# A change to a kernel

A Trainium2 kernel in Tile for eight cores. Each change is traced through the code before it is run; then its result is given, and at the end why.

## The inputs

From the reference program:

~~~python
kernel_name = 'mk_adaln_d1_jaxref_r8_442876'
~~~

The reference program's inputs, by name, type and shape, before any split over the cores:

~~~text
L0_attn_X: bfloat16 [4, 1024, 128]
L0_attn_Wq: bfloat16 [128, 128]
L0_attn_bq: bfloat16 [128]
L0_attn_Wk: bfloat16 [128, 128]
L0_attn_bk: bfloat16 [128]
L0_attn_Wv: bfloat16 [128, 128]
L0_attn_bv: bfloat16 [128]
L0_attn_Wo: bfloat16 [128, 128]
L0_attn_bo: bfloat16 [128]
L0_ffn_Wqkv: bfloat16 [6, 128, 3072]
L0_ffn_q_scale: bfloat16 [6, 64]
L0_ffn_k_scale: bfloat16 [6, 64]
L0_ffn_Wo: bfloat16 [6, 1024, 128]
L0_ffn_ln_g: bfloat16 [6, 128]
L0_ffn_ln_b: bfloat16 [6, 128]
L0_ffn_W1: bfloat16 [6, 128, 682]
L0_ffn_b1: bfloat16 [6, 682]
L0_ffn_W2: bfloat16 [6, 341, 128]
L0_ffn_b2: bfloat16 [6, 128]
L0_c: bfloat16 [4, 128]
L0_wmod: bfloat16 [128, 768]
~~~

## The kernel

This version passes the check below. Parts that the changes do not touch are left out, as marked.

~~~python
import numpy as np
import ml_dtypes
import concourse.bass as bass
from concourse import mybir
AF = mybir.ActivationFunctionType
ALU = mybir.AluOpType
bf = mybir.dt.bfloat16
f32 = mybir.dt.float32
T = 512
H = 34
W = H + T
NEG = -1e30
# ... lines 13 to 16 left out
def _tables():
    half = np.arange(0, 64, 2, dtype=np.float64)
    inv = 1.0 / 10000.0 ** (half / 64)
    base = (half + 0.4 * 64) / (1.4 * 64)
    t = np.arange(-H, T, dtype=np.float64)
    ang = inv[:, None] * t[None, :]
    sc = base[:, None] ** ((t[None, :] - 239.0) / 16.0)
    tabs = np.stack([np.cos(ang) * sc, np.sin(ang) * sc, np.cos(ang) / sc, np.sin(ang) / sc])
    tabs = np.tile(tabs, (1, 4, 1)).transpose(1, 0, 2)
    kk = (np.arange(128) % 64)[:, None]
    a = np.arange(96)[None, :]
    m = np.where((kk <= a) & (a <= kk + 32), 0.0, NEG)
    mask = m
    a = np.arange(33)[None, :]
# ... lines 31 to 49 stand in the diff
    b = ml_dtypes.bfloat16
# ... lines 51 to 57 stand in the diff
    nc = tc.nc
# ... lines 59 to 68 stand in the diff
    flag_d = nc.inline_tensor(flag_np, name="k_flag")
    X = ins["L0_attn_X"].rearrange("b s d -> (b s) d")
    with (
        tc.sbuf_pool(name="wts", bufs=1) as wp,
        tc.sbuf_pool(name="keep", bufs=1) as kp,
        tc.psum_pool(name="big", bufs=3) as big,
        tc.psum_pool(name="small", bufs=2) as small,
    ):
        def bigt(name):
            return big.tile([128, 2, 512], f32, name=name, tag="big")
        def smallt(name, shape=(128, 512), dt=f32):
            return small.tile(list(shape), dt, name=name, tag="small")
        A.preload_act_table_set(LN_SET)
        sp, gq = nc.sync, nc.gpsimd
        stream = tc.sbuf_pool(name="st2", bufs=2)
        s2 = stream.__enter__()
# ... lines 85 to 91 stand in the diff
        R = prep.tile([128, 128], bf, name="R")
        R2 = prep.tile([128, 128], bf, name="R2")
        c_b = prep.tile([128, 1], bf, name="c_b")
        ones32 = prep.tile([128, 32], bf, name="ones32")
        wpad = prep.tile([128, 2, 4, 4, 32], bf, name="wpad")
# ... lines 97 to 101 left out
        sp.dma_start(out=Xt[:, 0:4, :], in_=X[bass.ds(pid * 512, 512), :].rearrange("(p t) d -> p t d", t=4))
        nc.scalar.dma_start(out=cst[:, 0:128], in_=cst_d[:, 0:128])
        sp.dma_start(out=wmod[:], in_=ins["L0_wmod"][:, :])
        nc.scalar.dma_start(
            out=Xt[:, 4:8, :],
            in_=X[bass.ds((pid // 2) * 1024 + (1 - odd) * 512, 512), :].rearrange("(p t) d -> p t d", t=4),
        )
        for i, nm in ((1, "Wk"), (0, "Wq"), (2, "Wv"), (3, "Wo")):
            sp.dma_start(out=wat[:, i, :], in_=ins["L0_attn_" + nm][:, :])
        nc.scalar.dma_start(out=cst[:, 128:], in_=cst_d[:, 128:])
# ... lines 112 to 121 stand in the diff
            rows[name] = o
            o += n
            if n0 is None:
                return R[o - n : o, :]
            return R2[o - n - n0 : o - n0, :]
        b1 = ins["L0_ffn_b1"]
        for nm in ("bq", "bk"):
            src = ins["L0_attn_" + nm].rearrange("(u g e) -> u g e", u=4, g=4)
            gq.dma_start(out=put(nm, 4).rearrange("u (g e) -> u g e", g=4)[:, :, 0:8], in_=src)
        gq.dma_start(out=put("bo", 1), in_=ins["L0_attn_bo"].rearrange("(o d) -> o d", o=1))
        gq.dma_start(out=bv_row[:], in_=ins["L0_attn_bv"].rearrange("(o d) -> o d", o=1))
# ... lines 133 to 140 stand in the diff
        wo_all = wp.tile([128, 6, 8, 128], bf, name="wo_all")
        w1_all = wp.tile([128, 6, 682], bf, name="w1_all")
        w2_all = wp.tile([128, 6, 3, 128], bf, name="w2_all")
        wqk = []
        def load_wqk(l):
            t_ = wp.tile([128, 2048], bf, name="wstage", bufs=1)
            sp.dma_start(out=t_[:], in_=ins["L0_ffn_Wqkv"][l, :, 0:2048])
            t2_ = wp.tile([128, 2, 4, 2, 4, 32], bf, name="wqk", bufs=3)
# ... lines 149 to 154 left out
        sp.dma_start(out=w1_all[:], in_=ins["L0_ffn_W1"].rearrange("l d f -> d l f"))
        load_wqk(0)
        sp.dma_start(out=wv_all[:], in_=ins["L0_ffn_Wqkv"][:, :, 2048:3072].rearrange("l d f -> d l f"))
        sp.dma_start(out=wo_all[:], in_=ins["L0_ffn_Wo"].rearrange("l (c p) d -> p l c d", p=128))
        for l in range(6):
            sp.dma_start(out=w2_all[:, l, 0:2, :], in_=ins["L0_ffn_W2"][l, 0:256, :].rearrange("(c p) d -> p c d", p=128))
        sp.dma_start(out=w2_all[0:85, :, 2, :], in_=ins["L0_ffn_W2"][:, 256:341, :].rearrange("l p d -> p l d"))
        sp.dma_start(out=put("lng", 6), in_=ins["L0_ffn_ln_g"][:, :])
        sp.dma_start(out=put("lnb", 6), in_=ins["L0_ffn_ln_b"][:, :])
        sp.dma_start(out=put("b2", 6), in_=ins["L0_ffn_b2"][:, :])
        for nm, src in (("qs", "L0_ffn_q_scale"), ("ks", "L0_ffn_k_scale")):
            for ab in range(2):
                dst = put(f"{nm}{ab}", 6)
                for g in range(4):
                    sp.dma_start(out=dst[:, 32 * g : 32 * g + 32], in_=ins[src][:, 32 * ab : 32 * ab + 32])
        for c in range(3):
            for nm, off in (("b1a", 0), ("b1g", 341)):
                n = min(128, 341 - c * 128)
                sp.dma_start(out=put(f"{nm}{c}", 6)[:, 0:n], in_=b1[:, off + c * 128 : off + c * 128 + n])
# ... lines 174 to 176 left out
        eps = kp.tile([128, 1], f32, name="eps")
# ... lines 178 to 182 left out
        def token_norm(m):
            ks = slice(4 * m, 4 * m + 4)
# ... lines 185 to 188 left out
            A.activation(rs[:, ks], mv[:, ks, 1], AF.Ln, bias=eps[:])
            A.activation(rs[:, ks], rs[:, ks], AF.Exp, scale=-0.5)
            for k in range(4 * m, 4 * m + 4):
                V.tensor_scalar(xn[:, k, :], Xt[:, k, :], mv[:, k, 0:1], rs[:, k : k + 1], op0=ALU.subtract, op1=ALU.mult)
        vec = kp.tile([128, nrows], f32, name="vec")
# ... lines 194 to 199 left out
        ones1 = kp.tile([1, 128], bf, name="ones1")
        V.memset(ones1[:], 1.0)
        nqs = kp.tile([128, 12], f32, name="nqs")
        def modulation(mp, c_col, wmod_, mod_):
            e_ = mp.tile([128, 1], f32, name="e_")
            A.activation(e_[:], c_col, AF.Exp, scale=-1.0)
# ... lines 206 to 217 left out
            V.tensor_reduce(mod_[:], ps[:], op=ALU.add, axis=mybir.AxisListType.X)
# ... lines 219 to 221 left out
            ab_ = mp.tile([128, 2], f32, name="ab")
# ... lines 223 to 228 left out
        mod = kp.tile([128, 6], f32, name="mod")
        gabo = kp.tile([128, 1], f32, name="gabo")
        modulation(prep, c_b[:], wmod, mod)
        token_norm(0)
        ps = smallt("ps_vec0", (128, 128), bf)
# ... lines 234 to 237 left out
        X1 = kp.tile([128, T], f32, name="X1res")
        rall = kp.tile([128, 6 * 64], f32, name="rall")
        rng_a = kp.tile([128, 2, 3, 2], f32, name="rng_a")
        with tc.sbuf_pool(name="att", bufs=1) as ap, tc.sbuf_pool(name="attp", bufs=4) as app:
# ... lines 242 to 270 left out
            def proj_k(u, m):
                ps = smallt("ps_k")
                PE.matmul(ps[:], wpad[:, 1, u].rearrange("d g e -> d (g e)"), hT[:, 512 * m : 512 * m + 512], start=True, stop=True)
                if u == m == 0:
                    A.activation(KT[:, u, 512 * m : 512 * m + 512], ps[:], AF.Identity, bias=vcol("bk", u))
# ... lines 276 to 288 left out
            def busy(ps, n, cols=512):
                for _ in range(n):
                    PE.matmul(ps, ident, cst[:, 0:cols], start=True, stop=True, skip_group_check=True)
            def scores(h, u, kp_):
                sc = [bigt("sca"), bigt("scb")]
                for kk in range(2):
                    kb = 2 * kp_ + kk
                    for g in range(4):
                        r0 = slice(32 * g, 32 * g + 8)
                        PE.matmul(
                            sc[g // 2][:, g % 2, 256 * kk : 256 * kk + 256],
                            KT[r0, u, 128 * kb : 128 * kb + 128], QT[r0, u, 256 * h : 256 * h + 256],
                            start=True, stop=True, tile_position=(32 * g, 0), skip_group_check=True,
                        )
                for i in range(2):
                    p_ = app.tile([128, 2, 512], bf, name="pm", bufs=6)
                    A.activation(p_[:], sc[i][:], AF.Exp, scale=1.0 / float(np.sqrt(8.0)))
                    pm[h, u, kp_, i] = p_
            def values(h, u, kp_):
                if kp_ == 0:
                    acc[h, u] = smallt("acc", (128, 2, 256))
                for kk in range(2):
                    kb = 2 * kp_ + kk
                    for what in range(2):
                        for g in range(4):
                            PE.matmul(
                                acc[h, u][32 * g : 32 * g + 32, what, :], ones32[:] if what else VA[:, kb, 4 * u + g, :],
                                pm[h, u, kp_, g // 2][:, g % 2, 256 * kk : 256 * kk + 256],
                                start=(kb == 0 and what == 0), stop=(kb == 7), tile_position=(0, 32 * g), skip_group_check=True,
                            )
# ... lines 319 to 341 left out
            def out_b(h):
# ... lines 343 to 348 left out
                else:
                    A.activation(sq0[:, hs], xc[:, hs], AF.Square)
            def out_c(h):
                hs = slice(256 * h, 256 * h + 256)
                ps = smallt("ps_var0", (128, 256))
                PE.matmul(ps[:], mean_w, sq0[:, hs], start=True, stop=True)
                A.activation(lv[:, hs], ps[:], AF.Ln, bias=eps[:])
                A.activation(lv[:, hs], lv[:, hs], AF.Exp, scale=-0.5)
# ... lines 357 to 365 left out
                else:
                    A.copy(xs[64:128, H + 257 : H + T], x[64:128, 256 : T - 1])
            def tables(l):
                TC = TCs[l] = s2.tile([128, 2, 2, W], bf, name="TC")
                TS = TSs[l] = s2.tile([128, 2, 2, W], bf, name="TS")
# ... lines 371 to 376 left out
            every = [kp.tile([128, 8, H], bf, name=f"every{i}") for i in range(2)]
# ... lines 378 to 383 left out
            vt = kp.tile([128, 8, 8, 66], bf, name="V0")
            vh = kp.tile([128, 8, 66], bf, name="VH0")
            flag64 = kp.tile([128, 64], bf, name="flag64")
            with tc.manual_schedule(engines={mybir.EngineType.PE, mybir.EngineType.Activation}):
# ... lines 388 to 392 left out
                scores(*steps[0])
                recs = {}
                for k, (h, u, k_) in enumerate(steps):
                    if k + 1 < 32:
                        scores(*steps[k + 1])
# ... lines 398 to 400 left out
                    values(h, u, k_)
# ... lines 402 to 416 left out
                    if k == 11:
# ... lines 418 to 420 left out
                        lnb_b = kp.tile([128, 6], bf, name="lnb_b")
# ... lines 422 to 457 left out
        with (
            tc.sbuf_pool(name="wk", bufs=3) as wk,
            tc.sbuf_pool(name="wk1", bufs=1) as w1p,
        ):
# ... lines 462 to 470 left out
            def layer(l, x, xs, ev):
# ... lines 472 to 478 left out
                sqs = {}
# ... lines 480 to 482 left out
                def unit(u, w):
                    ps = bigt("ps_qk")
                    busy(ps[:, 0, :], 1)
                    for ab in range(2):
                        PE.matmul(ps[:, ab, :], wview(w, u, ab), xm, start=True, stop=True)
                    e = Es[u, w] = wk.tile([128, 2, 512], bf, name="E", bufs=6)
                    A.copy(e[:], ps[:])
                def square(u, w):
                    e = Es[u, w]
                    sq = sqs[u, w] = wk.tile([128, 2, 512], bf, name="sq", bufs=4)
                    if u in (1, 3):
                        A.activation(sq[:], e[:], AF.Square)
                    else:
                        (V if u == 0 else G).tensor_tensor(sq[:], e[:], e[:], op=ALU.mult)
                t2p = {}
                def rope_pool(w):
                    t2 = t2p[w] = wk.tile([128, 2, 512], bf, name="t2p", bufs=2)
                    for ab in range(2):
                        G.tensor_tensor(t2[:, ab, :], Es[3, w][:, 1 - ab, :], TS[:, w, ab, H:W], op=ALU.mult)
                def rope(u, w):
                    e = Es.pop((u, w))
                    t1 = wk.tile([128, 2, 512], bf, name="t1", tag="t1", bufs=2)
# ... lines 505 to 507 left out
                    else:
                        t2 = wk.tile([128, 2, 512], bf, name="t2", bufs=2)
# ... lines 510 to 512 left out
                def vproj(j):
                    ps = smallt("ps_vj")
                    c0 = 1 if j < 0 else H + 64 * j
                    wv = wv_all[:, l].rearrange("d (a s f) -> d a s f", a=2, s=2)
                    for s in range(2):
                        PE.matmul(ps[64 * s : 64 * s + 64, :], xs[:, c0 : c0 + 64], wv[:, :, s, :], start=True, stop=True, tile_position=(0, 64 * s))
                    pv3 = ps[:].rearrange("p (h d) -> p h d", h=8)
                    if j < 0:
                        A.mul(vh[:, :, 0:64], pv3, flag[:])
# ... lines 522 to 552 stand in the diff
                        nbs = nbss.pop((pp, s))
                        for w in range(2):
                            d_ = dest(u, w)
                            V.tensor_tensor(d_, d_, nbs[:, w : w + 1, :].to_broadcast([128, 2, 512]), op=ALU.mult)
                EH = wk.tile([128, 2, 4, 2, 33], bf, name="EH", bufs=1)
                def halo_unit():
                    psh = bigt("psh")
                    for w in range(2):
                        for u in range(4):
                            for ab in range(2):
                                PE.matmul(psh[:, w, 33 * (2 * u + ab) : 33 * (2 * u + ab) + 33], wview(w, u, ab), xs[:, 1:H], start=True, stop=True)
                    A.copy(EH[:].rearrange("p w u a f -> p w (u a f)"), psh[:, :, 0:264])
                    sqh = wk.tile([128, 2, 4, 2, 33], bf, name="sqh", bufs=1)
# ... lines 566 to 591 stand in the diff
                        G.tensor_tensor(EH[:, :, :, ab, :], EH[:, :, :, ab, :], nbhs[:], op=ALU.mult)
                    t1h = wk.tile([128, 2, 4, 2, 33], bf, name="t1h", bufs=1)
                    t2h = wk.tile([128, 2, 4, 2, 33], bf, name="t2h", bufs=1)
                    for w in range(2):
                        f = slice(32, 33) if w == 0 else slice(0, 33)
                        n = 1 if w == 0 else 33
                        tf = slice(1 + f.start, 1 + f.stop)
                        for ab in range(2):
                            G.tensor_tensor(
                                t1h[:, w, :, ab, f], EH[:, w, :, ab, f], TC[:, w, ab : ab + 1, tf].to_broadcast([128, 4, n]), op=ALU.mult
                            )
                            G.tensor_tensor(
                                t2h[:, w, :, ab, f], EH[:, w, :, 1 - ab, f], TS[:, w, ab : ab + 1, tf].to_broadcast([128, 4, n]), op=ALU.mult
                            )
                        dst = Q[:, :, :, 31:32] if w == 0 else KH[:, :, :, 0:33]
                        G.tensor_tensor(dst, t1h[:, w, :, :, f], t2h[:, w, :, :, f], op=ALU.add)
                def scores(pp, i, nbusy):
                    sc = [bigt("sc0"), bigt("sc1")]
                    busy(sc[0][:, 0, :], nbusy)
                    for c in range(4):
                        for g in range(4):
                            r0 = slice(32 * g, 32 * g + 32)
                            PE.matmul(
                                sc[g // 2][32 * c : 32 * c + 32, g % 2, 0:384].rearrange("p (j q) -> p j q", j=4), ident[r0, r0],
                                (mask if c % 2 == g % 2 else mask_r)[r0, :].unsqueeze(1).to_broadcast([32, 4, 96]),
                                start=True, stop=False, tile_position=(32 * g, 32 * c), skip_group_check=True,
                            )
                    for jj in range(4):
                        j = 4 * i + jj
                        n = 96 if j < 7 else 64
                        for ab in range(2):
                            for s in range(2):
                                for g in range(4):
                                    r0 = slice(32 * g, 32 * g + 32)
                                    PE.matmul(
                                        sc[g // 2][64 * s : 64 * s + 64, g % 2, 96 * jj : 96 * jj + n],
                                        K[r0, 2 * pp + s, ab, 64 * j : 64 * j + 64],
                                        Q[r0, 2 * pp + s, ab, 32 + 64 * j : 32 + 64 * j + n],
                                        start=False, stop=True, tile_position=(32 * g, 64 * s), skip_group_check=True,
                                    )
                    for gp in range(2):
                        p = wk.tile([128, 2, 4, 96], bf, name="P", bufs=8)
                        A.activation(p[:].rearrange("p i j q -> p i (j q)"), sc[gp][:, :, 0:384], AF.Exp, scale=8.0)
                        P[pp, i, gp] = p
                def pblk(pp, g, j):
                    return P[pp, j // 4, g // 2][:, g % 2, j % 4, :]
                PH = wk.tile([128, 4, 2, 33], bf, name="PH", bufs=2)
                def halo_scores(pp):
                    sc = [bigt("sch0"), bigt("sch1")]
                    for g in range(4):
                        PE.matmul(sc[g // 2][:, g % 2, 0:33], ident, mask_h[:, 0:33], start=True, stop=False, skip_group_check=True)
                    for ab in range(2):
                        for s in range(2):
                            for g in range(4):
                                r0 = slice(32 * g, 32 * g + 32)
                                PE.matmul(
                                    sc[g // 2][64 * s : 64 * s + 33, g % 2, 0:33],
                                    KH[r0, 2 * pp + s, ab, 0:33], Q[r0, 2 * pp + s, ab, 31:64],
                                    start=False, stop=True, tile_position=(32 * g, 64 * s), skip_group_check=True,
                                )
                    for gp in range(2):
                        A.activation(PH[:, 2 * gp : 2 * gp + 2, pp, :], sc[gp][:, :, 0:33], AF.Exp, scale=8.0)
                attns = {}
                def values(t, pp):
                    if pp == 0:
                        attns[t] = wk.tile([128, 16, 64], bf, name="attn", tag="attn", bufs=4)
                    pv = bigt("pv")
                    def mm(s, out, lt, rh, pos, start=False):
                        PE.matmul(out, lt, rh, start=start, stop=True, tile_position=pos, skip_group_check=True)
                    for s in range(2):
                        hs = slice(64 * s, 64 * s + 64)
                        mm(s, pv[:, s, 260:261], ident[hs, :], cst[hs, 0:1], (64 * s, 0), True)
                    for j, dq, q0, q1 in ((2 * t, 0, 0, 96), (2 * t + 1, 64, 0, 64), (2 * t - 1, 0, 64, 96)):
                        for g in range(4):
                            hh = 4 * pp + g
                            for s in range(2):
                                hs = slice(64 * s, 64 * s + 64)
                                out = pv[dq : dq + q1 - q0, s, 65 * g : 65 * g + 65]
                                if j < 0:
                                    hs = slice(64 * s, 64 * s + 33)
                                    mm(s, out, PH[hs, g, pp, 1:33], vh[hs, hh, 0:65], (64 * s, 0))
                                else:
                                    mm(s, out, pblk(pp, g, j)[hs, q0:q1], vt[hs, j, hh, 0:65], (64 * s, dq))
                    pv4 = pv[:, :, 0:260].rearrange("p s (g d) -> p s g d", g=4)
                    b0 = 64 * l + 16 * t + 8 * pp
                    rec = rall[:, b0 : b0 + 8].rearrange("p (s g) -> p s g", s=2)
                    V.reciprocal(rec, pv4[:, :, :, 64])
                    V.tensor_tensor(
                        attns[t][:, 8 * pp : 8 * pp + 8, :].rearrange("p (s g) d -> p s g d", s=2),
                        pv4[:, :, :, 0:64], rec.unsqueeze(3).to_broadcast([128, 2, 4, 64]), op=ALU.mult,
                    )
                def flip(t, pp):
                    ps = smallt("ps_at", (128, 4, 128), bf)
                    at = attns[t][:].rearrange("p h d -> p (h d)")
                    for c in range(4):
                        PE.transpose(ps[:, c, :], at[:, 512 * pp + 128 * c : 512 * pp + 128 * c + 128], ident)
                    A.copy(attnT[:, 4 * pp : 4 * pp + 4, 128 * t : 128 * t + 128], ps[:])
                x1 = s2.tile([128, T], f32, name="x1", bufs=1)
                xs2 = s2.tile([128, T], bf, name="xs2", bufs=1)
                def query_m1():
                    nh = bigt("nh")
                    for k2 in (0, 4):
                        for pp in range(2):
                            for g in range(4):
                                for s in range(2):
                                    h0 = 64 * s
                                    col = 2 * pp + g // 2
                                    q0 = 64 * (g % 2)
                                    p1 = PH[h0 : h0 + 33, g, pp, 0:1]
                                    lt = vh[h0 : h0 + 33, 4 * pp + g, 0:64] if k2 == 0 else flag64[h0 : h0 + 33, :]
                                    PE.matmul(nh[q0 : q0 + 64, s, k2 + col : k2 + col + 1], lt, p1, start=True, stop=True, tile_position=(h0, q0), skip_group_check=True)
                    rh = wk.tile([128, 2, 4], f32, name="rh", bufs=1)
                    V.tensor_scalar(rh[:], nh[:, :, 4:8], 1e-30, None, op0=ALU.max)
                    V.reciprocal(rh[:], rh[:])
                    aTh = wk.tile([128, 4, 2], bf, name="aTh", bufs=1)
                    V.tensor_tensor(aTh[:].rearrange("p c s -> p s c"), nh[:, :, 0:4], rh[:], op=ALU.mult)
                    return aTh
                def wo_m1(aTh):
                    ps = smallt("ps_wh", (128, 1))
                    for c in range(8):
                        pp, s, gg = c // 4, (c // 2) % 2, c % 2
                        PE.matmul(ps[:], wo_all[:, l, c, :], aTh[:, 2 * pp + gg, s : s + 1], start=(c == 0), stop=(c == 7))
# ... lines 714 to 719 left out
                def wo_half(hf):
                    c0, c1 = 256 * hf, 256 * hf + 256
                    ps = smallt("ps_wo", (128, 256))
                    for c in range(4, 8):
                        PE.matmul(ps[:], wo_all[:, l, c, :], attnT[:, c, c0:c1], start=(c == 4), stop=(c == 7))
                    V.tensor_tensor(x1[:, c0:c1], ps[:], x1[:, c0:c1], op=ALU.add)
                    d1 = min(c1, T - 1)
                    A.copy(xs2[64:128, c0 + 1 : d1 + 1], x1[64:128, c0:d1])
                    V.tensor_copy(xs2[0:64, c0:c1], x1[0:64, c0:c1])
                xnew = s2.tile([128, T], f32, name="x")
                xsn = s2.tile([128, W], bf, name="xs") if l < 5 else None
                hn = wk.tile([128, T], bf, name="hn", tag="hn", bufs=1)
                lnsq = wk.tile([128, T], bf, name="lnsq", tag="lnsq", bufs=1)
                lnv = wk.tile([128, T], f32, name="lnv", tag="lnv", bufs=1)
                def ln(hf):
                    hs = slice(256 * hf, 256 * hf + 256)
                    ps = smallt("ps_xc", (128, 256))
                    PE.matmul(ps[:], center, xs2[:, hs], start=True, stop=True)
                    A.activation(lnsq[:, hs], ps[:], AF.Square)
                    pv_ = bigt("ps_var")
                    busy(pv_[:, 0, :], 2)
                    PE.matmul(pv_[:, 0, 0:256], mean_w, lnsq[:, hs], start=True, stop=True)
                    A.activation(lnv[:, hs], pv_[:, 0, 0:256], AF.Ln, bias=eps[:])
                    A.activation(lnv[:, hs], lnv[:, hs], AF.Exp, scale=-0.5)
                    V.tensor_tensor(hn[:, hs], ps[:], lnv[:, hs], op=ALU.mult)
                def ff_up(hn):
                    us, pss = [], []
                    for c in range(3):
                        n = min(128, 341 - 128 * c)
                        ps = bigt("ps_f")
                        busy(ps[:, 0, :], 4 if c == 0 else 0)
# ... lines 751 to 753 left out
                        gl = wk.tile([128, T], bf, name="gl", bufs=3)
                        A.activation(gl[0:n, :], ps[0:n, 1, :], AF.Gelu, bias=vcol(f"b1g{c}", l)[0:n])
                        uu = wk.tile([128, T], bf, name="uu", bufs=3)
# ... lines 757 to 759 left out
                def ff_down(us):
                    ps = smallt("ps_w2")
                    busy(ps[:], 2)
# ... lines 763 to 773 left out
                    if l < 5:
                        A.copy(xsn[64:128, H + 1 : H + T], xnew[64:128, 0 : T - 1])
# ... lines 776 to 778 left out
                with tc.manual_schedule(engines={E_.PE, E_.Activation, E_.DVE}):
                    unit(0, 0)
                    square(0, 0)
                    unit(0, 1)
                    square(0, 1)
                    unit(1, 0)
                    unit(1, 1)
                    rope(0, 0)
                    square(1, 0)
                    unit(2, 0)
                    square(2, 0)
                    square(1, 1)
                    unit(2, 1)
                    square(2, 1)
                    rope(0, 1)
                    ss0 = norms(0)
                    sqh = halo_unit()
                    nn0 = norms2(ss0)
                    rope(1, 0)
                    unit(3, 0)
                    rope_pool(0)
                    vproj(1)
                    spread(0, nn0, 2)
                    rope(1, 1)
                    unit(3, 1)
                    rope_pool(1)
                    square(3, 0)
                    square(3, 1)
                    scale(0)
                    vproj(2)
                    vproj(3)
                    scores(0, 0, 0)
# ... lines 811 to 845 stand in the diff
                    aTh = query_m1()
                    flip(0, 1)
                    values(3, 1)
                    wo_m1(aTh)
                    wo_half(0)
                    flip(3, 1)
# ... lines 852 to 856 left out
                    A.preload_act_table_set("gelu_and_others")
                    us = ff_up(hn)
                    if l < 5:
                        A.preload_act_table_set(LN_SET)
# ... lines 861 to 866 left out
            fin = wk.tile([128, 514], bf, name="fin", tag="attn", bufs=4)
            lo_, hi_ = float(2.0**-96), float(2.0**96)
            nr = 6 * 64
            ok = wk.tile([128, nr], f32, name="ok", tag="t1", bufs=2)
            V.tensor_scalar(ok[:], rall[:], lo_, None, op0=ALU.is_ge)
            V.scalar_tensor_tensor(ok[:], rall[:], hi_, ok[:], op0=ALU.is_le, op1=ALU.mult)
            okr = kp.tile([128, 2], f32, name="okr")
# ... lines 874 to 876 left out
            V.tensor_reduce(okr[:, 0:1], ok[:], op=ALU.min, axis=mybir.AxisListType.X)
            oka = kp.tile([128, 2, 3, 2], f32, name="oka")
            V.tensor_scalar(oka[:, :, :, 0:1], rng_a[:, :, :, 0:1], hi_, None, op0=ALU.is_le)
            V.tensor_scalar(oka[:, :, :, 1:2], rng_a[:, :, :, 1:2], lo_, None, op0=ALU.is_ge)
            V.tensor_reduce(okr[:, 1:2], oka[:], op=ALU.min, axis=mybir.AxisListType.XYZ)
            V.tensor_scalar(okr[:], okr[:], -1.0, 1.0, op0=ALU.mult, op1=ALU.add)
            V.tensor_tensor(fin[:, 512:514], okr[:], okr[:], op=ALU.max)
            y = wk.tile([128, T], bf, name="y", tag="attn", bufs=4)
# ... lines 885 to 890 left out
            allv = w1p.tile([128, 8, 514], bf, name="allv", tag="attnT")
            with tc.collective(replica_groups=GROUPS, shared_outs=[allv[:]], sems=1) as cc:
                cc.remote_dma_broadcast_einops(allv[:], fin[:], remote_sem=cc.sems[0], repeat="R p f -> S p R f")
                cc.wait_inc(cc.sems[0], 16, acquire=[allv[:]])
            nc.sync.dma_start(
# ... lines 896 to 902 stand in the diff
            V.tensor_scalar(bad_i[:], bad_f[:], 0.0, None, op0=ALU.is_gt)
        stream.__exit__(None, None, None)
        bad = nc.values_load(bad_i[0:1, 0:1], min_val=0, max_val=1)
        def ln_cols(pool, src, n, out_f32):
            xb = pool.tile([128, n], bf, name="ln_xb")
            V.tensor_copy(xb[:], src)
            pm_ = smallt("ln_mean", (128, n))
            PE.matmul(pm_[:], mean_w, xb[:], start=True, stop=True)
            V.tensor_tensor(out_f32, src, pm_[:], op=ALU.subtract)
            sq_ = pool.tile([128, n], bf, name="ln_sq")
            A.activation(sq_[:], out_f32, AF.Square)
            pv_ = smallt("ln_var", (128, n))
            PE.matmul(pv_[:], mean_w, sq_[:], start=True, stop=True)
            r_ = pool.tile([128, n], f32, name="ln_r")
            A.activation(r_[:], pv_[:], AF.Ln, bias=eps[:])
            A.activation(r_[:], r_[:], AF.Exp, scale=-0.5)
            V.tensor_tensor(out_f32, out_f32, r_[:], op=ALU.mult)
        def softmax_rows(pool, s_, n, scale, h, width):
            m_ = pool.tile([128, 1], f32, name="m_")
            V.tensor_reduce(m_[:], s_, op=ALU.max, axis=mybir.AxisListType.XY if n > 1 else mybir.AxisListType.X)
            V.tensor_scalar(m_[:], m_[:], -scale, None, op0=ALU.mult)
            p_ = pool.tile([128, width], bf, name="p_")
            A.activation(p_[:].rearrange("q (n k) -> q n k", n=n) if n > 1 else p_[:], s_, AF.Exp, bias=m_[:], scale=scale)
            return p_
        def again():
            with tc.sbuf_pool(name="again", bufs=1) as r1, tc.sbuf_pool(name="again2", bufs=2) as r2:
                slow = r1.tile([128, 448], bf, name="slow")
                sp.dma_start(out=slow[:], in_=slow_d[:, :])
                same = slow[:, 320:448]
                wat_ = r1.tile([128, 4, 128], bf, name="wat_")
                for i, nm in enumerate(("Wq", "Wk", "Wv", "Wo")):
                    sp.dma_start(out=wat_[:, i, :], in_=ins["L0_attn_" + nm][:, :])
                wmod_ = r1.tile([128, 768], bf, name="wmod_")
                sp.dma_start(out=wmod_[:], in_=ins["L0_wmod"][:, :])
                bvr = r1.tile([1, 128], bf, name="bvr")
                sp.dma_start(out=bvr[:], in_=ins["L0_attn_bv"].rearrange("(o d) -> o d", o=1))
# ... lines 939 to 986 left out
                with tc.For_i(0, 4, 1) as b:
                    sp.dma_start(out=c_b[:], in_=ins["L0_c"][bass.ds(b, 1), :].rearrange("o d -> d o"))
                    V.tensor_copy(c_f[:], c_b[:])
                    modulation(r1, c_f[:], wmod_, mod_)
                    sp.dma_start(out=Xt_[:], in_=X[bass.ds(b * 1024, 1024), :].rearrange("(k p) d -> p k d", p=128))
# ... lines 992 to 995 left out
                    for m in range(2):
                        cs = slice(512 * m, 512 * m + 512)
# ... lines 998 to 1000 left out
                    for m in range(2):
                        cs = slice(512 * m, 512 * m + 512)
# ... lines 1003 to 1012 left out
                    with tc.For_i(0, 8, 1) as t:
                        qb = r2.tile([128, 4, 128], bf, name="qb")
                        V.tensor_copy(qb[:], QT_[:, :, bass.ds(t * 128, 128)])
                        for u in range(4):
                            for g in range(4):
                                r0 = slice(32 * g, 32 * g + 8)
                                s_ = bigt("s_")
                                for m in range(2):
                                    PE.matmul(
                                        s_[:, m, :], qb[r0, u, :], KT_[r0, u, 512 * m : 512 * m + 512],
                                        start=True, stop=True, tile_position=(32 * g, 0),
                                    )
                                p_ = softmax_rows(r2, s_[:], 2, 1.0 / float(np.sqrt(8.0)), 4 * u + g, 1024)
# ... lines 1026 to 1047 left out
                    for m in range(2):
                        cs = slice(512 * m, 512 * m + 512)
# ... lines 1050 to 1054 left out
                    with tc.For_i(0, 6, 1) as l:
                        sp.dma_start(out=wst[:], in_=ins["L0_ffn_Wqkv"][bass.ds(l, 1), :, 0:2048].rearrange("o d f -> (o d) f"))
# ... lines 1057 to 1072 left out
                        for w, nm in ((0, "qs"), (1, "ks")):
                            c0 = H + 160
# ... lines 1075 to 1080 left out
                        with tc.For_i(0, 8, 1) as t:
# ... lines 1082 to 1120 left out
                            for u in range(4):
                                for g in range(4):
                                    hd = 4 * u + g
                                    r0 = slice(32 * g, 32 * g + 32)
# ... lines 1125 to 1198 left out
~~~

## The check

Each version is built for the chip and then run in the instruction-level simulator with its race detector on. The run must end, and the outputs must be finite and agree with the reference within bounds. A version can fail by a data race, a semaphore race, a deadlock, NaN or inf, wrong values, a read of memory that it has not written, or a refusal by the build. The simulator fills memory that was never written with NaN and refuses most reads of bytes that still belong to an earlier tile. Tile gives a tile its slot at its first write; tiles of one tag take their slots in the order in which the code first writes them, while other ready work may be reordered; a deadlock over slots is found when the kernel is built.

## Change 1, to the kernel above

~~~diff
--- before.py
+++ after.py
@@ -31,19 +31,15 @@
     m = np.where((kk < 33) & (kk - 32 <= a) & (a <= kk), 0.0, NEG)
     mask_h = np.tile(m, (1, 2))
     grp = np.arange(128) // 32
-    sel = np.zeros((128, 4, 16))
-    for w in range(2):
-        for s in range(2):
-            for g in range(4):
-                sel[grp == g, w * 2 + s, w * 8 + s * 4 + g] = 1.0
+    sel = np.zeros((128, 32))
+    sel[np.arange(128), grp] = 1.0
+    selb = np.zeros((128, 128))
+    for c in range(4):
+        for g in range(4):
+            selb[32 * c + g, grp == g] = 1.0
     cst = np.concatenate(
-        [np.eye(128), mask, mask_h, sel.reshape(128, 64), np.full((128, 128), 1.0 / 128), np.eye(128) - 1.0 / 128, np.roll(mask, 32, axis=0)], axis=1
+        [np.eye(128), mask, mask_h, sel, np.full((128, 128), 1.0 / 128), np.eye(128) - 1.0 / 128, np.roll(mask, 32, axis=0), selb], axis=1
     )
-    selb = np.zeros((16, 4, 128))
-    for w in range(2):
-        for s in range(2):
-            for g in range(4):
-                selb[w * 8 + s * 4 + g, w * 2 + s, grp == g] = 1.0
     q, k = np.arange(128)[:, None], np.arange(160)[None, :]
     ok = (q <= k) & (k <= q + 32)
     slow = np.concatenate([np.where(ok & (k >= 32), 0.0, NEG), np.where(ok, 0.0, NEG), 1.0 * (grp[:, None] == grp[None, :])], axis=1)
@@ -51,7 +47,6 @@
     return (
         np.ascontiguousarray(tabs.astype(b)),
         np.ascontiguousarray(cst.astype(b)),
-        np.ascontiguousarray(selb.reshape(16, 512).astype(b)),
         np.ascontiguousarray(slow.astype(b)),
     )
 def kernel(tc, ins, outs):
@@ -59,10 +54,9 @@
     V, A, G, PE = nc.vector, nc.scalar, nc.gpsimd, nc.tensor
     pid = nc.partition_id()
     odd = pid % 2
-    tabs_np, cst_np, selb_np, slow_np = _tables()
+    tabs_np, cst_np, slow_np = _tables()
     tabs_d = nc.inline_tensor(tabs_np, name="k_tabs")
     cst_d = nc.inline_tensor(cst_np, name="k_cst")
-    selb_d = nc.inline_tensor(selb_np, name="k_selb")
     slow_d = nc.inline_tensor(slow_np, name="k_slow")
     flag_np = np.zeros((8, 128), np.float32)
     flag_np[1::2] = 1.0
@@ -85,7 +79,7 @@
         early = tc.sbuf_pool(name="early", bufs=1)
         prep = early.__enter__()
         Xt = prep.tile([128, 8, 128], bf, name="Xt")
-        cst = kp.tile([128, 128 + 96 + 66 + 64 + 256 + 96], bf, name="cst")
+        cst = kp.tile([128, 128 + 96 + 66 + 32 + 256 + 96 + 128], bf, name="cst")
         wat = prep.tile([128, 4, 128], bf, name="wat")
         wmod = prep.tile([128, 768], bf, name="wmod")
         bv_row = prep.tile([1, 128], bf, name="bv_row")
@@ -112,10 +106,11 @@
         ident = cst[:, 0:128]
         mask = cst[:, 128:224]
         mask_h = cst[:, 224:290]
-        sel = cst[:, 290:354].rearrange("p (k m) -> p k m", k=4)
-        mean_w = cst[:, 354:482]
-        center = cst[:, 482:610]
-        mask_r = cst[:, 610:706]
+        sel = cst[:, 290:322]
+        mean_w = cst[:, 322:450]
+        center = cst[:, 450:578]
+        mask_r = cst[:, 578:674]
+        selb = cst[:, 674:802]
         rows, o, n0 = {}, 0, None
         def put(name, n):
             nonlocal o
@@ -133,8 +128,6 @@
         n0 = o
         tabs = kp.tile([128, 4, W], bf, name="tabs")
         sp.dma_start(out=tabs[:], in_=tabs_d[:, :, :])
-        selb = kp.tile([16, 4, 128], bf, name="selb")
-        sp.dma_start(out=selb[:], in_=selb_d[:, :].rearrange("k (w m) -> k w m", w=4))
         flag = kp.tile([128, 1], f32, name="flag")
         gq.dma_start(out=flag[:], in_=flag_d[bass.ds(pid, 1), :].rearrange("o p -> p o"))
         wv_all = wp.tile([128, 6, 1024], bf, name="wv_all")
@@ -522,31 +515,34 @@
                     else:
                         A.copy(vt[:, j, :, 0:64], pv3)
                 def norms(pp):
-                    ssp = smallt("ssp", (16, 512))
-                    for s in range(2):
+                    ssp = smallt("ssp")
+                    for ab in range(2):
                         for w in range(2):
-                            for ab in range(2):
+                            for s in range(2):
+                                c0 = 32 * (2 * w + s)
                                 PE.matmul(
-                                    ssp[:], sel[:, 2 * w + s, :], sqs[2 * pp + s, w][:, ab, :],
-                                    start=(s == 0 and w == 0 and ab == 0), stop=(s == 1 and w == 1 and ab == 1),
+                                    ssp[c0 : c0 + 32, :], sel, sqs[2 * pp + s, w][:, ab, :],
+                                    start=(ab == 0), stop=(ab == 1), tile_position=(0, c0), skip_group_check=True,
                                 )
                     return ssp
                 def norms2(ssp):
-                    mx = wk.tile([16, 512], f32, name="mx", bufs=1)
+                    mx = wk.tile([128, 512], f32, name="mx", bufs=1)
                     V.tensor_scalar(mx[:], ssp[:], 1e-24, None, op0=ALU.max)
                     A.activation(mx[:], mx[:], AF.Ln, scale=float(2.0**32))
-                    nn = wk.tile([16, 512], bf, name="nn", bufs=2)
+                    nn = wk.tile([128, 512], bf, name="nn", bufs=2)
                     A.activation(nn[:], mx[:], AF.Exp, scale=-0.5)
                     return nn
                 nbss = {}
                 def spread(pp, nn, nbusy):
+                    nbt = [bigt("nb0"), bigt("nb1")]
+                    busy(nbt[0][:, 0, :], nbusy)
                     for s in range(2):
-                        nb = bigt("nb")
-                        busy(nb[:, 0, :], nbusy)
                         for w in range(2):
-                            PE.matmul(nb[:, w, :], selb[:, 2 * w + s, :], nn[:], start=True, stop=True)
+                            r0 = slice(64 * w + 32 * s, 64 * w + 32 * s + 32)
+                            PE.matmul(nbt[s][:, w, :], selb[r0, :], nn[r0, :], start=True, stop=True, tile_position=(r0.start, 0))
+                    for s in range(2):
                         nbs = nbss[pp, s] = wk.tile([128, 2, 512], bf, name="nbs", bufs=3)
-                        A.mul(nbs[:], nb[:], float(2.0**16))
+                        A.mul(nbs[:], nbt[s][:], float(2.0**16))
                 def scale(pp):
                     for s in range(2):
                         u = 2 * pp + s
@@ -566,26 +562,28 @@
                     G.tensor_tensor(sqh[:], EH[:], EH[:], op=ALU.mult)
                     return sqh
                 def halo_norm(sqh):
-                    ssh = smallt("ssh", (16, 2, 33))
+                    ssh = smallt("ssh", (128, 2, 33))
                     for pp in range(2):
-                        for s in range(2):
+                        for ab in range(2):
                             for w in range(2):
-                                for ab in range(2):
+                                for s in range(2):
+                                    c0 = 32 * (2 * w + s)
                                     PE.matmul(
-                                        ssh[:, pp, :], sel[:, 2 * w + s, :], sqh[:, w, 2 * pp + s, ab, :],
-                                        start=(s == 0 and w == 0 and ab == 0), stop=(s == 1 and w == 1 and ab == 1),
+                                        ssh[c0 : c0 + 32, pp, :], sel, sqh[:, w, 2 * pp + s, ab, :],
+                                        start=(ab == 0), stop=(ab == 1), tile_position=(0, c0), skip_group_check=True,
                                     )
-                    mxh = wk.tile([16, 2, 33], f32, name="mxh", bufs=1)
+                    mxh = wk.tile([128, 2, 33], f32, name="mxh", bufs=1)
                     V.tensor_scalar(mxh[:], ssh[:], 1e-24, None, op0=ALU.max)
                     A.activation(mxh[:], mxh[:], AF.Ln, scale=float(2.0**32))
-                    nnh = wk.tile([16, 2, 33], bf, name="nnh", bufs=1)
+                    nnh = wk.tile([128, 2, 33], bf, name="nnh", bufs=1)
                     A.activation(nnh[:], mxh[:], AF.Exp, scale=-0.5)
                     return nnh
                 def halo_scale(nnh):
                     nbh = smallt("nbh", (128, 2, 4, 33))
                     for w in range(2):
                         for u in range(4):
-                            PE.matmul(nbh[:, w, u, :], selb[:, 2 * w + u % 2, :], nnh[:, u // 2, :], start=True, stop=True)
+                            r0 = slice(64 * w + 32 * (u % 2), 64 * w + 32 * (u % 2) + 32)
+                            PE.matmul(nbh[:, w, u, :], selb[r0, :], nnh[r0, u // 2, :], start=True, stop=True, tile_position=(r0.start, 0))
                     nbhs = wk.tile([128, 2, 4, 33], bf, name="nbhs", bufs=1)
                     A.mul(nbhs[:], nbh[:], float(2.0**16))
                     for ab in range(2):
@@ -811,35 +809,35 @@
                     rope(2, 0)
                     ss1 = norms(1)
                     scores(0, 1, 0)
+                    vproj(4)
                     rope(2, 1)
                     nn1 = norms2(ss1)
+                    vproj(5)
                     rope(3, 0)
                     nnh = halo_norm(sqh)
-                    vproj(4)
+                    spread(1, nn1, 0)
                     halo_scale(nnh)
                     rope(3, 1)
                     values(1, 0)
-                    spread(1, nn1, 0)
-                    vproj(5)
+                    vproj(6)
                     scale(1)
+                    vproj(7)
                     values(2, 0)
-                    vproj(6)
-                    vproj(7)
+                    scores(1, 0, 0)
+                    values(3, 0)
+                    scores(1, 1, 0)
+                    vproj(0)
+                    vproj(-1)
                     flip(1, 0)
                     halo_scores(0)
-                    values(3, 0)
-                    vproj(0)
-                    vproj(-1)
                     flip(2, 0)
-                    scores(1, 0, 0)
+                    halo_scores(1)
+                    flip(3, 0)
                     values(0, 0)
-                    scores(1, 1, 0)
-                    flip(3, 0)
-                    halo_scores(1)
+                    values(1, 1)
                     flip(0, 0)
-                    values(1, 1)
+                    values(2, 1)
                     wo_first()
-                    values(2, 1)
                     flip(1, 1)
                     values(0, 1)
                     flip(2, 1)
@@ -896,7 +894,7 @@
                 out=outs[0].rearrange("b s d -> (b s) d").rearrange("(r p t) d -> p r (t d)", r=8, p=128), in_=allv[:, :, 0:512]
             )
             ps = smallt("ps_bad", (1, 8, 2))
-            PE.matmul(ps[:], cst[:, 354:355], allv[:, :, 512:514], start=True, stop=True)
+            PE.matmul(ps[:], cst[:, 322:323], allv[:, :, 512:514], start=True, stop=True)
             bad_f = kp.tile([1, 1], f32, name="bad_f")
             V.tensor_reduce(bad_f[:], ps[:], op=ALU.max, axis=mybir.AxisListType.XY)
             bad_i = kp.tile([1, 1], mybir.dt.int32, name="bad_i")
~~~

### Trace

1. The hunks in order.
 - `_tables`: `sel` becomes [128,32], `selb` becomes [128,128] and joins `cst`. The return drops one array.
 - Kernel head: `selb_d` goes.
 - `cst` widens from 706 to 802 columns.
 - The views `sel`, `mean_w`, `center`, `mask_r`, `selb` get new columns.
 - The [16,4,128] tile `selb` and its DMA go.
 - `norms`: `ssp` is [128,512] in one "small" bank, written by four column tiles.
 - `norms2`: `mx`, `nn` go to 128 partitions.
 - `spread`: two "big" tiles at once, matmuls with K=32 at row tiles.
 - `halo_norm`: `ssh` [128,2,33], column tiles.
 - `halo_scale`: `nbh` [128,2,4,33] in "small", K=32 row tiles.
 - Layer order: `vproj`, `spread`, `scores`, `values`, `flip`, `halo_scores` are moved.
 - `ps_bad`: the column becomes 322.

2. Constants. The concatenation is 128 + 96 + 66 + 32 + 128 + 128 + 96 + 128 = 802, equal to the tile's 128+96+66+32+256+96+128 = 802. The offsets are `sel` 290:322, `mean_w` 322:450, `center` 450:578, `mask_r` 578:674, `selb` 674:802. All meet end to end. Column 322 is the first of `mean_w`, every entry 1/128, as column 354 was. `cst[:, 128:]` is loaded by the scalar queue's DMA, which covers `selb`. Space: +96 columns × 2 = +192 bytes, minus 1024 bytes for the removed tile. `mx` and `nn` keep their per-partition bytes. Closed.

3. `norms`. Does a `start` in one column tile clear another's bits? For ab=0 the order is w=0 s=0 (c0=0), w=0 s=1 (32), w=1 s=0 (64), w=1 s=1 (96), then ab=1 in the same order with `start=False`. The Trainium skill, on PSUM, gives the zero region as the 2 KiB bank times the 32-partition quadrants written. Each output is exactly one quadrant (M=32), so c0=32 does not clear c0=0. At ab=1 the bits are set and the values add. All four read K=128 from row 0, hence one row group, and differ only in column tile. The same page allows different column tiles to access one bank at once. Closed.

4. Values through the new layout. `sel[:, g]` sums over group g, so row c0+g of `ssp` holds group g and rows c0+4..c0+31 hold 0. `mx` clamps these to 1e-24; Ln(1e-24·2^32) is finite, and Exp of -0.5 times it is about 1.5e7, finite in bf16. In `spread` r0 = 64w+32s equals c0 = 32(2w+s), and `selb[32c+g, grp == g]` is 1 while its rows 4..31 of a block are 0. The product gives nn of group g on each partition of the group. No NaN: all 128 rows of `ssp` are written. Closed.

5. `halo_norm`. `ssh[c0:c0+32, pp, :]`: pp=0 finishes ab=0 and ab=1 on all quadrants before pp=1's `start` clears their bits. The finished data stays. All 128 rows and both pp are written. Closed.

6. `spread`, banks. A big tile is [128,2,512] fp32 = 4 KiB, two banks, so `nbt[s][:, w, :]` is one bank each. The trips are s=0 w=0: rows 0, bank nb0/0; s=0 w=1: rows 64, nb0/1; s=1 w=0: rows 32, nb1/0; s=1 w=1: rows 96, nb1/1. Four row tiles use four banks. `busy` writes nb0/0 with K=128 first, which uses rows 0-31 as well, so its row groups overlap those of the following matmul. No two disjoint row tiles share a bank here. Closed.

7. `spread`, slots. "big" has 3 slots; nb0 and nb1 take two, and each is read by an `A.mul` that follows both matmul pairs. Neither waits for a third tile. The pairs from `scores(0, 1, 0)` are released by Exps placed earlier on ScalarE. `nbs` has 3 slots: two from pp=0 are read by `scale(0)`, earlier on VectorE, so the fourth write has a release to wait for. Closed.

8. `halo_scale`, the same question: which bank does each row tile write? `nbh = smallt("nbh", (128, 2, 4, 33))` is 2·4·33 = 264 fp32 = 1056 bytes, all within one 2 KiB bank. The new line is `r0 = slice(64 * w + 32 * (u % 2), ...)` with `tile_position=(r0.start, 0)`. Trips:
 - w=0 u=0: rows 0-31, columns 0:33.
 - w=0 u=1: rows 32-63, columns 33:66.
 - w=0 u=2: rows 0-31, columns 66:99.
 - w=0 u=3: rows 32-63, columns 99:132.
 - w=1 u=0: rows 64-95, columns 132:165.
 - w=1 u=3: rows 96-127, columns 231:264.
 Each output has M=128, so every one touches all four quadrants of that single bank.

9. Does anything order trips u=0 and u=1? Both are on TensorE and nothing stands between them. The Trainium skill, on TensorE, says matmuls on distinct row groups run concurrently, with starts about 4 ns apart. The PSUM page says different row tiles may not access one bank at the same time, that software must prevent it, and that two such writes of one tiling mode into one bank × quadrant raise `PSUM_COLLISION` at 4 or more fp32 columns. Here there are 33 columns. Tile's same-bank serialization covers pairs of two engines; two TensorE instructions get queue order only, which its notes call insufficient across row tiles. Disjoint columns do not help, as collision is by bank × quadrant.

10. Is that a rule the rest keeps? In `scores`, `sc[g // 2][..., g % 2, ...]` gives row tile 32g its own bank; `values` uses `pv[.., s, ..]` with row tile 64s; `query_m1` uses `nh[.., s, ..]` with row tile 64s. The removed `selb[:, 2 * w + u % 2, :]` had K=16 from row 0 on every trip, one row tile. So `halo_scale` alone among the printed lines puts several row tiles in one bank. The suspicion stands.

11. The new order, dependencies. `values(1,0)` reads vt 2, 3, 1; `values(2,0)` reads 4, 5, 3, with 4 and 5 issued earlier; `values(3,0)` reads 6, 7, 5, likewise. `values(0,0)` reads vt 0, 1, vh and PH pp=0, after `vproj(0)`, `vproj(-1)` and `halo_scores(0)`. `scores(1,0,0)` follows `scale(1)`. `wo_first` comes after `flip(0..3, 0)`. P has 8 tiles a layer and 8 slots; attn needs 4 and has 4. Closed.

12. The new order, small slots. `ss1`, `vproj(4)`, `vproj(5)`, `ssh`, `nbh` share two slots. `vproj(5)` needs the slot of `ss1` or that of `vproj(4)`; `ss1` is read by VectorE in `norms2`, which waits on `rope(2,1)` and no later PE tile. `ssh` is read before `spread(1)`. No cycle appears. Closed.

13. Weighing. Constants, accumulation flags, slots and order hold. The one fault is in `halo_scale`: adjacent matmuls from row tiles 0 and 32 (then 64 and 96) write one bank with nothing to keep them apart, in every layer. The forecast is a PSUM bank conflict between TensorE writes, reported as a race. The remaining doubt is whether the check models conflict between row tiles.

Verdict before the run: it fails with a data race (chance of passing: 17 in 100).

### Result

The version deadlocked.

~~~text
concourse.bass_interp.DeadlockException: Deadlock detected!
Tile wstage_3694 (needed by I-3695, InstDMACopy from kernel.py::140) is waiting for a slot of tag 'wstage' (without tag= or offset=, a tile's tag is its name) of pool 'wts' (bufs=1); all of that tag's slots are held by wstage_2584.
Tile TC_3742 (needed by I-3744, InstTensorScalarPtr from kernel.py::366) is waiting for a slot of tag 'TC' (without tag= or offset=, a tile's tag is its name) of pool 'st2' (bufs=2); all of that tag's slots are held by TC_2632, TC_774.
Tile TS_3743 (needed by I-3746, InstTensorScalarPtr from kernel.py::367) is waiting for a slot of tag 'TS' (without tag= or offset=, a tile's tag is its name) of pool 'st2' (bufs=2); all of that tag's slots are held by TS_2633, TS_775.
Tile wqk_2586 (needed by I-2587, InstTensorCopy from kernel.py::143) is waiting for a slot of tag 'wqk' (without tag= or offset=, a tile's tag is its name) of pool 'wts' (bufs=3); all of that tag's slots are held by wqk_159, wqk_198, wqk_203.
Tile sq_1589 (needed by I-1590, InstActivation from kernel.py::487) is waiting for a slot of tag 'sq' (without tag= or offset=, a tile's tag is its name) of pool 'wk' (bufs=4); all of that tag's slots are held by sq_1551, sq_1559, sq_1579, sq_1587.
If the tiles on a line above must be live at the same time, raise bufs= for their tag or give some of them another tag.
Core 0, ins I-1596, InstTensorCopy from kernel.py::482 deadlocked waiting for instruction I-1590, InstActivation from kernel.py::487 to start in instruction I-1596
Core 0, ins I-1598, InstTensorTensor from kernel.py::489 deadlocked waiting for instruction I-1596, InstTensorCopy from kernel.py::482 to complete in instruction I-1598
Core 0, ins I-1598, InstTensorTensor from kernel.py::489 deadlocked waiting for instruction I-1590, InstActivation from kernel.py::487 to start in instruction I-1598
[cut]
~~~

## Trying a fix

`sq_1589`, the `sq` of `square(1, 1)`, finds all four slots held; by code order `sq_1551`, `sq_1559`, `sq_1579` and `sq_1587` are (0,0), (0,1), (1,0) and (2,0). Only `norms(0)` can free one early. The change made `ab` its outer loop, so its fourth matmul reads (1,1) before any earlier tile gets its second, last read. TensorE thus waits for the Square on ScalarE, which waits for a slot. The old order finished (0,0) first. The `wstage`, `wqk`, `TC` and `TS` lines are later work; the message is cut. The repair tried here finishes a tile before (1,1) is read: `ab` goes innermost, with no extra buffer. `halo_norm` reads one tile `sqh`, so it is free of this. The separate bank fault of steps 8 to 10 is mended too, with one bank per row tile.

~~~diff
--- before.py
+++ after.py
@@ -517,7 +517,7 @@
                 def norms(pp):
                     ssp = smallt("ssp")
-                    for ab in range(2):
+                    for s in range(2):
                         for w in range(2):
-                            for s in range(2):
+                            for ab in range(2):
                                 c0 = 32 * (2 * w + s)
                                 PE.matmul(
@@ -580,11 +580,14 @@
                     return nnh
                 def halo_scale(nnh):
-                    nbh = smallt("nbh", (128, 2, 4, 33))
+                    nbh = [bigt("nbh0"), bigt("nbh1")]
                     for w in range(2):
                         for u in range(4):
                             r0 = slice(64 * w + 32 * (u % 2), 64 * w + 32 * (u % 2) + 32)
-                            PE.matmul(nbh[:, w, u, :], selb[r0, :], nnh[r0, u // 2, :], start=True, stop=True, tile_position=(r0.start, 0))
+                            f0 = 33 * (u // 2)
+                            PE.matmul(nbh[u % 2][:, w, f0 : f0 + 33], selb[r0, :], nnh[r0, u // 2, :], start=True, stop=True, tile_position=(r0.start, 0))
                     nbhs = wk.tile([128, 2, 4, 33], bf, name="nbhs", bufs=1)
-                    A.mul(nbhs[:], nbh[:], float(2.0**16))
+                    nbv = nbhs[:].rearrange("p w (c s) f -> p w s c f", s=2)
+                    for s in range(2):
+                        A.mul(nbv[:, :, s], nbh[s][:, :, 0:66].rearrange("p w (c f) -> p w c f", c=2), float(2.0**16))
                     for ab in range(2):
                         G.tensor_tensor(EH[:, :, :, ab, :], EH[:, :, :, ab, :], nbhs[:], op=ALU.mult)
~~~

The two matmuls on (0,0) now come first in `norms(0)`, so a slot frees for (1,1); each quadrant still starts at `ab == 0`. In `halo_scale` the four row tiles get four banks. Its two "big" tiles are the new risk: with `nb0` and `nb1` they make four over three slots, but the multiplies of `spread` stand earlier on ScalarE and release them. A hidden deadlock in the new layer order, or the rearranged output view, could still fail. Chance of passing: 77 in 100.

The patched version passed the check.

The pass confirms that the two edits together build and run clean; neither was tested alone, the bank edit was never shown necessary, and the patched version was not run on a chip. The patch cures the deadlock. It gives up the alternation of column tiles at each matmul in `norms`, and `halo_scale` takes two "big" tiles. More `bufs` for `sq` is another place, at a cost in space. Calling the other waiting tags later work rests partly on left-out lines.

## Why change 1 failed

The rule that decides the case: by the check's text, tiles of one tag get their slots in the written order of their first writes; and a slot frees only after its tile's last use, here its last read. `tc.manual_schedule` keeps TensorE and ScalarE in written order, so neither can step past the wait. Before the change, `ab` innermost in `norms` protected these lines, although six squares were already written ahead of `norms(0)` with `bufs=4`.

On a chip. The build stops while the instructions are being ordered, so no program exists and nothing reaches a chip.

The trace in hindsight. No step visited tag `sq`. Step 3 unrolled the new `norms` correctly but tested only PSUM bits and bank access, never asking when each operand is last read. Steps 7, 11 and 12 covered "big", `nbs`, P, attn and small slots, so step 13's "slots and order hold" was unchecked and false. Its forecast of a data race was false too, and so was its claim of one fault, in `halo_scale`.

The printed order `square(2, 0)` then `square(1, 1)`, against `bufs=4`, was the place to start counting.

Steps 8 to 10 found `halo_scale` putting several row tiles in one bank, against a rule on the PSUM page. The build stopped before that could be tested, and the patched version mends it together with the loop order, so no run decides whether the check would have reported it.

To carry over. When a change reorders the loops that consume pooled tiles, recount which tile's last read comes before the first read of each tile still waiting for a slot, using the tag's written order and `bufs`.
